# A change to a kernel

A Trainium2 kernel in raw Bass. Each change is traced through the code before it is run; then its result is given, and at the end why.

## The inputs

From the reference program:

~~~python
kernel_name = 'mk_lm_tower_d1_tok_ids512_r4_daef56'
~~~

The reference program's inputs, by name, type and shape:

~~~text
x: int32 [16, 256]
fside_BS_position: float32 [16, 256]
L0_tok_embeddings: float32 [3072, 128]
L0_tok_centers: float32 [3072]
L0_tok_log_variances: float32 [3072]
L0_attn_W_DQ: float32 [128, 64]
L0_attn_W_UQ: float32 [64, 256]
L0_attn_W_QR: float32 [64, 256]
L0_attn_W_DKV: float32 [128, 128]
L0_attn_W_UK: float32 [128, 64]
L0_attn_W_UV: float32 [128, 128]
L0_attn_W_KR: float32 [128, 64]
L0_attn_W_VR: float32 [128, 512]
L0_attn_W_O: float32 [512, 128]
L0_attn_q_ln_w: float32 [64]
L0_attn_kv_ln_w: float32 [128]
L0_attn_q_head_norm_w: float32 [64]
L0_attn_k_head_norm_w: float32 [64]
L0_ffn_w1: float32 [64, 128, 256]
L0_ffn_b1: float32 [64, 256]
L0_ffn_w2: float32 [64, 256, 128]
L0_ffn_b2: float32 [64, 128]
L0_ffn_router_w: float32 [128, 64]
L0_ffn_router_b: float32 [64]
~~~

## The kernel

This version passes the check below. Parts that the changes do not touch are left out, as marked.

~~~python
from contextlib import ExitStack
from dataclasses import dataclass
import numpy as np
import concourse.bass as bass
from concourse import mybir
F32 = mybir.dt.float32
F32R = mybir.dt.float32r
I32 = mybir.dt.int32
ACT = mybir.ActivationFunctionType
ALU = mybir.AluOpType
AX = mybir.AxisListType
P = 128
BATCH, SEQ, DIM = 16, 256, 128
TOKENS = BATCH * SEQ
TILES = TOKENS // P
# ... lines 16 to 27 left out
MASKED = -1.0e30
# ... lines 29 to 39 left out
BLOCKS = 24
HALVES = 2
SLOTS = 128
HALF_SLOTS = BLOCKS * SLOTS
HALF_TILES = TILES // HALVES
SLOT_TILES = HALVES * HALF_SLOTS // P
SPILL = HALVES * HALF_SLOTS
ROWS = SPILL + TOKENS
QUAD = 4
HRING = 3
LOADS_OF_HALF = HALF_SLOTS // P // QUAD
STORES_OF_HALF = LOADS_OF_HALF // HRING
# ... lines 52 to 54 left out
NH = HEADS + KV
LOW_AT, MIDDLE_AT, HIGH_AT = 34816, 53760, 135680
LATE_AT, TABLE_AT = 201984, 214272
def after(eng, sem, value):
    if not isinstance(value, int) or value > 0:
        eng.wait_ge(sem, value)
def hold(eng, sem, value):
    eng.wait_ge(sem, value)
    if not isinstance(value, int):
        eng.nop(nofuse=True)
def chain(eng, sem, done):
    count = [done]
    def mark(instruction):
        instruction.then_inc(sem, 1)
        count[0] = count[0] + 1
    def settle():
        hold(eng, sem, count[0])
    def link(instruction):
        mark(instruction)
        settle()
    return mark, settle, link
def chained(eng, sem, done):
    return chain(eng, sem, done)[2]
def repeat(eng, step, n, body=2):
# ... lines 79 to 85 left out
def lm_tower(nc, tok, pos, emb, centers, logvar, w_dq, w_uq, w_qr, w_dkv, w_uk, w_uv, w_kr, w_vr, w_o,
             q_ln, kv_ln, q_hn, k_hn, w1, b1, w2, b2, router_rev, router_b_rev, rope_cos, rope_sin, out):
    comb_rows = nc.dram_tensor("comb_rows", [EXPERTS, TOKENS], F32, kind="Internal").ap()
    by_slot = nc.dram_tensor("by_slot", [ROWS, P], F32, kind="Internal").ap()
    early_rows = nc.dram_tensor("early_rows", [HALF_SLOTS, DIM], F32, kind="Internal").ap()
    late_rows = nc.dram_tensor("late_rows", [HALF_SLOTS + TOKENS // HALVES, DIM], F32, kind="Internal").ap()
    mixed_rows = (early_rows, late_rows)
    with ExitStack() as whole:
        scattered = [whole.enter_context(nc.semaphore(f"scattered{k}")) for k in range(HALVES)]
        rows_back = [whole.enter_context(nc.semaphore(f"rows_back{q}")) for q in range(TILES // QUAD)]
        def keep(name, shape, dt=F32):
            return whole.enter_context(nc.sbuf_tensor(name, shape, dt))
        h = keep("h", [P, TILES, DIM])
        ident = keep("ident", [P, P])
# ... lines 100 to 102 left out
        ones = keep("ones", [P, P])
        with ExitStack() as attention:
            def part(name, shape, dt=F32):
                return attention.enter_context(nc.sbuf_tensor(name, shape, dt))
# ... lines 107 to 122 left out
            wsum = part("wsum", [P, TILES])
            rsum = part("rsum", [P, TILES])
            source = part("source", [P, TILES], I32)
            mixed = part("mixed", [P, HRING, QUAD, DIM])
            stored = [attention.enter_context(nc.semaphore(f"mixed_stored{k}")) for k in range(HRING)]
            w_loaded = attention.enter_context(nc.semaphore("w_loaded"))
            late_s = Place(nc, LATE_AT)("late_s", [P, SLOT_TILES // HALVES, P])
            late_in = [attention.enter_context(nc.semaphore(f"late_in{k}")) for k in range(LOADS_OF_HALF)]
            with ExitStack() as tower:
                flag = tower.enter_context(nc.sbuf_tensor("flag", [1, 1], I32))
                e = embed_buffers(nc, tower)
                npos = tower.enter_context(nc.sbuf_tensor("npos", [P, TILES], F32))
                def load_weights(sp):
                    return load_attention(sp, w, w_loaded, w_dq, w_uq, w_qr, w_dkv, w_uk, w_uv, w_kr, w_vr, w_o,
# ... lines 137 to 146 stand in the diff
                rms = mid.enter_context(nc.sbuf_tensor("rms", [P, TILES, NH], F32))
                qkn = mid.enter_context(nc.sbuf_tensor("qkn", [P, 2, NH, HD], F32))
                v_s = mid.enter_context(nc.sbuf_tensor("v_s", [P, 2, 2, KV * HD], F32))
                q_t = mid.enter_context(nc.sbuf_tensor("q_t", [P, 2, GROUP, P], F32))
                k_t = mid.enter_context(nc.sbuf_tensor("k_t", [P, 2, SEQ], F32))
                neg_max = mid.enter_context(nc.sbuf_tensor("neg_max", [P, 4, HEADS], F32))
                rowsum = mid.enter_context(nc.sbuf_tensor("rowsum", [P, 4, HEADS], F32))
                rinv = mid.enter_context(nc.sbuf_tensor("rinv", [P, 4, HEADS], F32))
                rms_ready = mid.enter_context(nc.semaphore("rms_ready"))
                res_added = mid.enter_context(nc.semaphore("res_added"))
                tile_copied = mid.enter_context(nc.semaphore("tile_copied"))
                low = Place(nc, LOW_AT)
                middle = Place(nc, MIDDLE_AT)
                high = Place(nc, HIGH_AT)
# ... lines 161 to 165 left out
                gelu_out = high("gelu_out", [P, 4, HIDDEN // P, GT])
                weighed = high("weighed", [P, 2, GT])
                y_sum = high("y_sum", [P, SWEEPS, GROUPS, GT])
                loader = ExpertLoads(f, comb_t, comb_rows, w1, b1, w2, b2)
# ... lines 170 to 177 stand in the diff
                route(block, router, qk_normed, y_ready, mv_copied, comb_t, comb_rows, f, loader)
                experts(nc, block, mid, middle, high, h, ident, x_hi, x_lo, f, loader, b_t, gelu_out, weighed, y_sum,
                        router, out)
def load_attention(sp, w, loaded, w_dq, w_uq, w_qr, w_dkv, w_uk, w_uv, w_kr, w_vr, w_o, q_ln, kv_ln, q_hn, k_hn,
                   rope_cos, rope_sin):
    def load(to, source):
        sp.dma_start(to, source).then_inc(loaded, 16)
# ... lines 185 to 212 left out
def embed_buffers(nc, ctx):
    def sb(name, shape):
        return ctx.enter_context(nc.sbuf_tensor(name, shape, F32))
# ... lines 216 to 220 left out
def slot_rows(half, i):
    first = half * HALF_SLOTS + i * QUAD * P
    return slice(first, first + QUAD * P)
def load_slots(sp, by_slot, half, gauss_s, slots_in):
    for i in range(LOADS_OF_HALF):
        sp.dma_start(gauss_s[:, i * QUAD:(i + 1) * QUAD, :],
                     by_slot[slot_rows(half, i), :].rearrange("(p s) d -> p s d", p=P)).then_inc(slots_in[i], 16)
def store_mixed(sp, mixed, rows, i, stored):
# ... lines 229 to 235 stand in the diff
        def sb(name, shape, dt=F32):
            return ctx.enter_context(nc.sbuf_tensor("b_" + name, shape, dt))
        def sem(name):
            handle = ctx.enter_context(nc.semaphore("b_" + name))
            numbers.append(handle.num)
            return handle
# ... lines 242 to 251 left out
        edge_diag = sb("edge_diag", [BLOCKS, 3, BLOCKS])
# ... lines 253 to 258 left out
        tokpos = sb("tokpos", [P, 3, TILES])
        own = sb("own", [P, BLOCKS, TILES])
# ... lines 261 to 273 left out
        top_a = sb("top_a", [P, QUAD, 8])
        top_b = sb("top_b", [P, TILES, 8])
# ... lines 276 to 281 stand in the diff
        gauss_s = sb("gauss_s", [P, SLOT_TILES // HALVES, P])
        gauss_t = sb("gauss_t", [P, 2, QUAD * P])
        ps_g = ctx.enter_context(nc.psum_tensor("b_ps_g", [P, 4, 512], F32))
        ps_a = ctx.enter_context(nc.psum_tensor("b_ps_a", [P, 512], F32))
        ps_b = ctx.enter_context(nc.psum_tensor("b_ps_b", [P, 512], F32))
        ps_turned = ctx.enter_context(nc.psum_tensor("b_ps_turned", [P, 512], F32))
# ... lines 288 to 301 left out
        edges_spread = sem("edges_spread")
# ... lines 303 to 306 left out
        counted = sem("counted")
# ... lines 308 to 315 left out
        slots_in = [sem(f"slots_in{k}") for k in range(LOADS_OF_HALF)]
        turned = sem("turned")
        copied = sem("copied")
# ... lines 319 to 324 stand in the diff
        def load_flag(eng, name):
            eng.wait_ge(flag_ready, 1)
            flag_of[name] = eng.value_load(flag[0:1, 0:1], min_val=0, max_val=P)
        block = ctx.enter_context(nc.Block(name="by_block"))
        bases_at = slice(0, BLOCKS * HALVES)
        edges_at = slice(bases_at.stop, bases_at.stop + 3 * BLOCKS)
        def of_tile(q, k):
            return ps_g[:, 2 * (q % 2) + k // 2, (k % 2) * 2 * P:(k % 2 + 1) * 2 * P]
        @block.sync
        def _(sp):
            sp.dma_start(tok_rows[:], tok.rearrange("b (t p) -> (b t) p", p=P)).then_inc(rows_in, 16)
            sp.dma_start(pos_rows[:], pos.rearrange("b (t p) -> (b t) p", p=P)).then_inc(rows_in, 16)
            sp.dma_start(tok_all[:], tok.rearrange("(a b) s -> a (b s)", a=1).broadcast_to([BLOCKS, TOKENS])
# ... lines 338 to 341 left out
            sp.dma_start(by_slot[0:SPILL, :].rearrange("(s p) d -> p s d", p=P),
                         zeros[:].unsqueeze(1).broadcast_to([P, SLOT_TILES, P])).then_inc(cleared, 16)
            sp.dma_start(table[:], emb.rearrange("(c p) d -> p c d", p=P)).then_inc(table_in, 16)
            load_weights(sp)
            for to, row in ((e["cent"], centers), (e["neg_prec"], logvar)):
                sp.dma_start(to[:], row.rearrange("(a n) -> a n", a=1).broadcast_to([P, CENTERS])
                             ).then_inc(wide_in, 16)
            sp.dma_start(mixed_rows[1][HALF_SLOTS:, :].rearrange("(t p) d -> p t d", p=P),
                         zeros[:].unsqueeze(1).broadcast_to([P, HALF_TILES, P])).then_inc(spare_cleared, 16)
            sp.wait_ge(scattered[0], 16 * HALF_TILES)
            load_slots(sp, by_slot, 0, gauss_s, slots_in)
# ... lines 353 to 360 stand in the diff
        def _(pool):
            pool.memset(ident[:], 0.0).then_inc(consts, 1)
            pool.memset(ones[:], 1.0).then_inc(consts, 1)
            pool.memset(zeros[:], 0.0).then_inc(consts, 1)
            pool.iota(block_col[:], pattern=[[0, 1]], base=0, channel_multiplier=1,
# ... lines 366 to 371 left out
            pool.affine_select(out=ident[:], in_=ident[:], compare_op=ALU.not_equal, fill=1.0, base=0,
                               pattern=[[-1, P]], channel_multiplier=1).then_inc(masks, 1)
            pool.affine_select(out=earlier[:], in_=ones[:], compare_op=ALU.is_gt, fill=0.0, base=0,
                               pattern=[[1, P]], channel_multiplier=-1).then_inc(masks, 1)
            pool.affine_select(out=goes_on[:].rearrange("p b (a t) -> p (b a) t", a=HALVES),
                               in_=ones[:, 0:1].unsqueeze(2).broadcast_to([P, BLOCKS * HALVES, HALF_TILES]),
                               compare_op=ALU.is_gt, fill=0.0, base=0,
                               pattern=[[0, BLOCKS * HALVES], [1, HALF_TILES]],
                               channel_multiplier=0).then_inc(masks, 1)
# ... lines 381 to 386 stand in the diff
                pool.wait_ge(chosen, t + 1)
                pool.indirect_dma_start(by_slot, bass.IndirectOffsetOnAxis(ap=dest[:, t:t + 1], axis=0),
                                        gauss[:, t, :], None).then_inc(scattered[t // HALF_TILES], 16)
            pool.drain()
            load_flag(pool, "pool")
        @block.scalar
        def _(act):
            act.wait_ge(blocks_in, 32)
            act.activation(block_exp[:], blocks[:, 1, :], ACT.Exp, scale=-1.0).then_inc(block_expd, 1)
            def squares(q):
                act.wait_ge(gathered, q + 1)
                if q >= 2:
                    act.wait_ge(z_ready, q - 1)
                for k in range(QUAD):
                    t = q * QUAD + k
                    last = act.activation(square[:, q % 2, k, :], of_tile(q, k)[:, 0:P], ACT.Square,
                                          bias=npos[:, t:t + 1])
                last.then_inc(squared, 1)
            def exponentials(q):
                act.wait_ge(z_ready, q + 1)
                act.activation(gauss[:, q * QUAD:(q + 1) * QUAD, :], z[:, q % 2], ACT.Exp).then_inc(gauss_ready, 1)
            def copy_turned(i):
                act.wait_ge(turned, i + 1)
                if i >= 2:
                    act.wait_ge(mixed_ready, i - 1)
                act.activation(gauss_t[:, i % 2], ps_turned[:], ACT.Copy).then_inc(copied, 1)
            def copy_mixed(i):
                act.wait_ge(mixed_ready, i + 1)
                if i >= HRING:
                    act.wait_ge(stored[i % HRING], 16 * (i // HRING))
                act.activation(mixed[:, i % HRING].rearrange("p s d -> p (s d)"), ps_mixed[:], ACT.Copy
# ... lines 418 to 430 stand in the diff
            load_flag(act, "act")
        @block.vector
        def _(dve):
            mark, settle, link = chain(dve, step_done, 0)
            def over_blocks(of_tiles):
                return of_tiles.unsqueeze(1).broadcast_to([P, BLOCKS, TILES])
            def over_tiles(of_blocks):
                return of_blocks.unsqueeze(2).broadcast_to([P, BLOCKS, TILES])
# ... lines 439 to 445 left out
            dve.scalar_tensor_tensor(out=abs_rows[:], in0=tok_f[:], scalar=CHR_JUMP, in1=pos_rows[:],
                                     op0=ALU.mult, op1=ALU.add).then_inc(abs_ready, 1)
# ... lines 448 to 450 left out
            dve.scalar_tensor_tensor(out=first_rows[:], in0=tok_f[:], scalar=float(SLOTS), in1=low_f[:],
                                     op0=ALU.mult, op1=ALU.add).then_inc(first_ready, 1)
# ... lines 453 to 457 left out
            dve.tensor_scalar(npos[:], ps_a[:, TILES:2 * TILES], -1.0, None, ALU.mult).then_inc(npos_ready, 1)
# ... lines 459 to 473 left out
            dve.tensor_reduce(counts[:], own[:].rearrange("p b (a t) -> p (b a) t", a=HALVES), AX.X, ALU.add
                              ).then_inc(counted, 1)
# ... lines 476 to 497 left out
            link(dve.tensor_tensor(slot[:], slot[:], spill[:], ALU.add))
            dve.tensor_copy(dest[:], slot[:])
            for k in range(HALVES):
                half = slice(k * HALF_TILES, (k + 1) * HALF_TILES)
                last = dve.tensor_scalar(source[:, half], slot[:, half], float(-k * HALF_SLOTS), float(HALF_SLOTS - 1),
# ... lines 503 to 508 stand in the diff
                    dve.wait_ge(gauss_ready, q - 1)
                for k in (0, 2):
# ... lines 511 to 524 left out
                for k in tiles:
                    t = q * QUAD + k
                    dve.scalar_tensor_tensor(out=gauss[:, t, :], in0=z[:, b, k, :],
# ... lines 528 to 543 stand in the diff
                                          op1=ALU.max))
            dve.tensor_reduce(doubts[:], doubt[:], AX.X, ALU.max).then_inc(doubts_ready, 1)
            dve.wait_ge(chosen, TILES)
            link(dve.reciprocal(rsum[:], wsum[:]))
# ... lines 548 to 551 left out
        def _(pe):
# ... lines 553 to 557 left out
            pe.transpose(ps_a[:, 2 * TILES:3 * TILES], first_rows[:], ident[0:TILES, 0:TILES]).then_inc(pos_turned, 1)
# ... lines 559 to 564 left out
                    last = pe.matmul(of_tile(q, k), is_block[:, t * P:(t + 1) * P],
                                     blocks[:].rearrange("b a j -> b (a j)"), start=True, stop=True)
                last.then_inc(gathered, 1)
            pe.wait_ge(blocks_ready, 1)
            gather(0)
            pe.wait_ge(edges_ready, 1)
            pe.matmul(ps_b[:, edges_at], ones[0:BLOCKS, :], edge_diag[:].rearrange("b a c -> b (a c)"), start=True,
                      stop=True).then_inc(edges_spread, 1)
            pe.wait_ge(counted, 1)
            pe.matmul(ps_b[:, bases_at], earlier[:], counts[:], start=True, stop=True).then_inc(based, 1)
            for q in range(1, QUADS):
                gather(q)
            def turn(i):
# ... lines 578 to 582 left out
            def mix(i):
                pe.wait_ge(copied, i + 1)
                after(pe, mixed_copied, i)
                for s in range(QUAD):
                    last = pe.matmul(ps_mixed[:, s * DIM:(s + 1) * DIM], gauss_t[:, i % 2, s * P:(s + 1) * P],
                                     table[:, i * QUAD + s, :], start=True, stop=True)
                last.then_inc(mixed_ready, 1)
            pe.wait_ge(table_in, 16)
            turn(0)
            for i in range(LOADS_OF_HALF):
                if i + 1 < LOADS_OF_HALF:
                    turn(i + 1)
                else:
                    pe.wait_ge(doubts_ready, 1)
                    pe.matmul(ps_a[0:1, 3 * TILES:3 * TILES + 1], doubts[:], ones[:, 0:1], start=True, stop=True
                              ).then_inc(flag_summed, 1)
                mix(i)
# ... lines 600 to 606 stand in the diff
    with ExitStack() as ctx:
        def sb(name, shape, dt=F32):
            return ctx.enter_context(nc.sbuf_tensor("g_" + name, shape, dt))
        def sem(name):
            return signals.enter_context(nc.semaphore("g_" + name))
# ... lines 612 to 616 left out
        wsum = sb("wsum", [P, RING])
        rsum = sb("rsum", [P, RING])
# ... lines 619 to 632 left out
        rows_out = sem("rows_out")
        def engine_program(eng, name, body):
            with eng.If(flag_of[name] > 0):
# ... lines 636 to 642 stand in the diff
                if in_range(t, TILES):
                    after(act, chosen, t - (RING - 1))
                    act.activation(z[:, r, :], cent[:], ACT.Square, bias=npos[:, bass.ds(t, 1)]).then_inc(squared, 1)
# ... lines 646 to 649 left out
            def copy_out(t, k):
                if in_range(t, TILES):
                    act.wait_ge(turned, t * PARTS + (k + 1))
                    after(act, product, (t - 1) * PARTS + (k + 1))
                    act.activation(gauss_t[:, k], ps_t[k][:], ACT.Copy).then_inc(copied, 1)
# ... lines 655 to 659 left out
            def body(act):
                act.activation(neg_prec[:], neg_prec[:], ACT.Exp, scale=-1.0).then_inc(prec_exp, 1)
                repeat(act, step, TILES, RING)
# ... lines 663 to 671 stand in the diff
            def step(t, r):
# ... lines 673 to 684 stand in the diff
            def select(t, r):
                link = chained(dve, sel_step, t * 5)
                hold(dve, gauss_ready, t + 1)
# ... lines 688 to 696 left out
            def step(t, r):
# ... lines 698 to 700 left out
                if in_range(done, TILES):
                    link = chained(dve, fin_step, done)
                    link(dve.reciprocal(rsum[:, ro:ro + 1], wsum[:, ro:ro + 1]))
                    dve.wait_ge(product, (done + 1) * PARTS)
                    dve.tensor_scalar(h[:, done, :], ps_h[:, ro % 2, 0:DIM], rsum[:, ro:ro + 1], None, ALU.mult
                                      ).then_inc(tile_done, 1)
# ... lines 707 to 712 stand in the diff
                dve.tensor_scalar(neg_prec[:], neg_prec[:], -0.5, None, ALU.mult).then_inc(prec, 1)
                repeat(dve, step, TILES, RING)
# ... lines 715 to 717 left out
        @block.tensor
        def _(pe):
# ... lines 720 to 739 left out
                    multiply(t - 1, (r - 1) % 2, k)
            def body(pe):
# ... lines 742 to 754 stand in the diff
    RES_COLS = C_COLS - C_KR
    KR_AT, RES_AT = slice(0, KV * DR), slice(KV * DR, RES_COLS)
    KV_COLS = KV * (DN + HD)
    SS_KV, SS_Q = 2 * P, 2 * P + QUAD
    with ExitStack() as ctx:
        def sb(name, shape, dt=F32):
            return ctx.enter_context(nc.sbuf_tensor("p_" + name, shape, dt))
        def sem(name):
            return signals.enter_context(nc.semaphore("p_" + name))
# ... lines 764 to 822 left out
        def both(n):
            first = tile_of(n)
# ... lines 825 to 827 left out
        def square(act, n):
            if in_range(n, TILES):
                act.wait_ge(roped, n + 2)
                after(act, head_sums, n - 2)
                act.activation(sq[:, n % 4:n % 4 + 2], qk[:, both(n)], ACT.Square).then_inc(squared, 2)
# ... lines 833 to 841 left out
        def head_means(dve, q):
            if in_range(q, QUADS):
                b = q % 2
                dve.wait_ge(head_sums, (q + 1) * QUAD)
                dve.scalar_tensor_tensor(out=hs[:, b, :, 0:HEADS], in0=hs[:, b, :, 0:HEADS], scalar=1.0 / HD,
                                         in1=eps_q[:, b].unsqueeze(2).broadcast_to([P, QUAD, HEADS]),
                                         op0=ALU.mult, op1=ALU.add)
                dve.tensor_scalar(hs[:, b, :, HEADS:NH], hs[:, b, :, HEADS:NH], 1.0 / HD, RMS_EPS, ALU.mult,
                                  ALU.add).then_inc(hs_ready, 1)
        def head_rms(dve, q):
            if in_range(q, QUADS):
                dve.wait_ge(h_rooted, q + 1)
# ... lines 854 to 873 stand in the diff
                if in_range(q, QUADS):
                    act.wait_ge(var_ready, q + 1)
                    act.activation(x_root[:, q % 2], var_eps[:, q % 2], ACT.Sqrt).then_inc(x_rooted, 1)
            def norm_x(q):
                if in_range(q, QUADS):
                    act.wait_ge(ln_ready, q + 1)
                    after(act, x_turned, q)
                    for k in range(QUAD):
                        last = act.activation(xn[:, k, :], h[:, q * QUAD + k, :], ACT.Identity,
                                              scale=rstd[:, q % 2, k:k + 1], bias=shift[:, q % 2, k:k + 1])
                    last.then_inc(x_normed, 1)
            def copy_x(q):
                if in_range(q, QUADS):
                    act.wait_ge(x_turned, q + 1)
                    act.activation(x_t[:, q % 2], ps_xkv[:], ACT.Copy).then_inc(x_copied, 1)
            def copy_c(q):
                if in_range(q, QUADS):
                    act.wait_ge(c_ready, q + 1)
                    after(act, ss_ready, q)
                    act.activation(ckv_sq[:], ps_xkv[:], ACT.Square)
                    act.activation(cq_sq[:], ps_cqs[:, 0:2 * P], ACT.Square)
                    act.activation(cq_t[:, q % 2], ps_cqs[:, 0:2 * P], ACT.Copy)
                    act.activation(ckv_t[:, q % 2], ps_xkv[:], ACT.Copy).then_inc(c_copied, 1)
            def root_kv(q):
                if in_range(q, QUADS):
                    act.wait_ge(kv_mean_ready, q + 1)
                    act.activation(kv_root[:], kv_mean[:], ACT.Sqrt).then_inc(kv_rooted, 1)
            def copy_tile(n):
                if in_range(n, TILES):
# ... lines 903 to 909 left out
                    act.wait_ge(res_added, n + 1)
                    act.activation(qk[:, t, HEADS:NH, 0:DN], k_nope, ACT.Copy, scale=rms_of)
                    act.activation(qk[:, t, HEADS:NH, DN:HD], k_rope, ACT.Copy)
                    act.activation(v_all[:, t, :], ps_rkv[:, b, RES_COLS:RES_COLS + KV_COLS][:, V_AT], ACT.Copy,
                                   scale=rms_of).then_inc(tile_copied, 1)
            def copy_late_turned(i):
                act.wait_ge(late_turned, i + 1)
                if i >= 2:
                    act.wait_ge(late_mixed, i - 1)
                act.activation(late_t[:, i % 2], ps_q[:, 1 + i % 2, :], ACT.Copy).then_inc(late_t_copied, 1)
            def copy_late_mixed(i):
                act.wait_ge(late_mixed, i + 1)
                act.wait_ge(stored[i % HRING], 16 * (STORES_OF_HALF + i // HRING))
                act.activation(mixed[:, i % HRING].rearrange("p s d -> p (s d)"), ps_rkv[:, 1 + i % 2, :], ACT.Copy
                               ).then_inc(late_copied, 1)
# ... lines 925 to 941 stand in the diff
                copy_c(s)
                root_heads(act, s - 2)
                copy_tile(first + 2)
                copy_tile(first + 3)
                root_x(s + 2)
                copy_x(s + 1)
# ... lines 948 to 952 left out
        def _(dve):
            mark, settle, link = chain(dve, dve_step, 0)
            def statistics(q):
                if in_range(q, QUADS):
                    b, at = q % 2, slice(q * QUAD, (q + 1) * QUAD)
                    dve.wait_ge(rows_back[q], 16 * QUAD)
# ... lines 959 to 985 left out
            def residual(n):
                if in_range(n, TILES):
                    t = tile_of(n)
                    dve.wait_ge(products, n + 1)
                    dve.scalar_tensor_tensor(out=h[:, t, :], in0=h[:, t, :], scalar=rsum[:, t:t + 1],
                                             in1=ps_rkv[:, n % SLOTS_OF, RES_AT], op0=ALU.mult, op1=ALU.add
                                             ).then_inc(res_added, 1)
            def rotate(n):
                if in_range(n, TILES):
# ... lines 995 to 999 left out
                    dve.wait_ge(tile_copied, n + 2)
# ... lines 1001 to 1005 left out
                    dve.tensor_tensor(pair[:, :, :, DN:HD], turned_cos[:], turned_sin[:], ALU.add).then_inc(roped, 2)
# ... lines 1007 to 1011 left out
            dve.wait_ge(w_loaded, 16 * LOADS_OF_ATTENTION)
# ... lines 1013 to 1028 left out
            for s in range(1, QUADS + 1):
                first = (s - 1) * QUAD
# ... lines 1031 to 1046 left out
        def _(pe):
            pe.wait_ge(w_loaded, 16 * LOADS_OF_ATTENTION)
# ... lines 1049 to 1052 left out
            def turn_late(i):
                pe.wait_ge(late_in[i], 16)
                after(pe, late_t_copied, i - 1)
                for s in range(QUAD):
                    last = pe.transpose(ps_q[:, 1 + i % 2, s * P:(s + 1) * P], late_s[:, i * QUAD + s, :], ident[:])
                last.then_inc(late_turned, 1)
            def mix_late(i):
                pe.wait_ge(late_t_copied, i + 1)
                after(pe, late_copied, i - 1)
                for s in range(QUAD):
# ... lines 1063 to 1068 stand in the diff
                                 stop=(j == GROUP - 1))
            last.then_inc(m_ready, 1)
            def turn_x(q):
                if in_range(q, QUADS):
                    pe.wait_ge(x_normed, q + 1)
                    after(pe, c_copied, q)
                    for k in range(QUAD):
                        last = pe.transpose(ps_xkv[:, k * P:(k + 1) * P], xn[:, k, :], ident[:])
                    last.then_inc(x_turned, 1)
            def latents(q):
                if in_range(q, QUADS):
                    pe.wait_ge(x_copied, q + 1)
                    after(pe, kv_mean_ready, q)
                    for g in range(2):
                        pe.matmul(ps_cqs[g * LQ:(g + 1) * LQ, 0:2 * P], w["latent"][:, C_Q:C_KV],
                                  x_t[:, q % 2, g * 2 * P:(g + 1) * 2 * P], start=True, stop=True)
                    pe.matmul(ps_xkv[:], w["latent"][:, C_KV:C_KR], x_t[:, q % 2], start=True, stop=True
                              ).then_inc(c_ready, 1)
            def sums(q):
                if in_range(q, QUADS):
                    pe.wait_ge(c_copied, q + 1)
                    for k in range(QUAD):
                        pe.matmul(ps_cqs[:, SS_KV + k:SS_KV + k + 1], ckv_sq[:, k * P:(k + 1) * P], ones[:, 0:1], start=True, stop=True)
                    for k in range(2):
                        last = pe.matmul(ps_cqs[:, SS_Q + k:SS_Q + k + 3:2], cq_sq[:, k * P:(k + 1) * P], halves[:],
                                         start=True, stop=True)
                    last.then_inc(ss_ready, 1)
            def pair(n):
                if in_range(n, TILES):
                    b = n // QUAD % 2
                    if n == 0:
                        pe.wait_ge(w_ready, 1)
                        pe.wait_ge(late_copied, LOADS_OF_HALF)
# ... lines 1102 to 1108 left out
                    for m in range(2):
                        k, slot = ORDER[(n + m) % QUAD], (n + m) % SLOTS_OF
                        at = slice(k * P, (k + 1) * P)
                        pe.matmul(ps_rkv[:, slot, 0:RES_COLS], x_t[:, b, at], w["latent"][:, W_RES], start=True,
# ... lines 1113 to 1126 stand in the diff
                pair(first + 2)
                sums(s)
                turn_x(s + 1)
        def last_head_sums(dve):
            sum_up(dve, TILES - 2)
            head_means(dve, QUADS - 1)
# ... lines 1133 to 1137 left out
def attend(nc, block, signals, h, ident, causal, w_out, k_scale, qk, v_all, rms, rms_ready, res_added, tile_copied, qkn, v_s, q_t,
# ... lines 1139 to 1142 left out
    with ExitStack() as ctx:
        def sb(name, shape, dt=F32):
            return ctx.enter_context(nc.sbuf_tensor(name, shape, dt))
        def sem(name):
            return signals.enter_context(nc.semaphore(name))
# ... lines 1148 to 1173 left out
        mixed = sem("mixed")
# ... lines 1175 to 1192 left out
        def _(act):
# ... lines 1194 to 1199 left out
            def copy_p(u, r, k):
                if in_range(u, UNITS):
                    act.wait_ge(p_turned, blocks_before(u, r) + k + 1)
                    act.activation(p_t[:, k], ps_p[:], ACT.Copy).then_inc(p_copied, 1)
# ... lines 1204 to 1519 left out
def routing(nc, signals, sb, lasting, ps_x, ps_l, ps_c, h, ident, ones_row, router_rev, router_b_rev, mv, rstd, x_hi,
            x_lo, comb_t, y_sum, f, b_t):
    QT = GT // P
    QUADS = TILES // QT
# ... lines 1524 to 1526 left out
    def sem(name):
        return signals.enter_context(nc.semaphore(name))
# ... lines 1529 to 1543 left out
    low = lasting("low", [P, QT, 8])
# ... lines 1545 to 1623 left out
    def copy_x(act, q):
        if in_range(q, QUADS):
            b = q % 2
            act.wait_ge(turned, q + 1)
            after(act, x_used, q - 1)
            act.activation(x_s[:, b], ps_x[b], ACT.Copy).then_inc(x_copied, 1)
            act.activation(x_hi[:, cols(q)], ps_x[b], ACT.Copy).then_inc(hi_ready, 1)
# ... lines 1631 to 1677 left out
    def choose_round(dve, q, n):
        taken, op = ROUNDS_OF_CHOICE[n]
        before = q * (2 * len(ROUNDS_OF_CHOICE) + 2)
        source = left if taken else neg_p(q)
# ... lines 1682 to 1697 left out
        before = q * (2 * rounds + 2)
# ... lines 1699 to 1713 left out
    def turn_x(pe, q):
        if in_range(q, QUADS):
            if q < ON_VECTOR:
                pe.wait_ge(normed, q + 1)
            else:
                pe.wait_ge(normed_late, q - ON_VECTOR + 1)
            after(pe, hi_ready, q - 1)
            for k in range(QT):
                last = pe.transpose(ps_x[q % 2][:, k * P:(k + 1) * P], xn[:, q % XN, k, :], ident[:])
            last.then_inc(turned, 1)
# ... lines 1724 to 1845 left out
def expert_buffers(nc, ctx, low, high):
    def sem(name):
        return ctx.enter_context(nc.semaphore(name))
# ... lines 1849 to 1859 left out
        "rows_out": sem("rows_out"),
# ... lines 1861 to 1894 left out
def experts(nc, block, signals, middle, high, h, ident, x_hi, x_lo, f, loader, b_t, gelu_out, weighed, y_sum, router,
            out):
    LAG = 4
    RING = LAG
# ... lines 1899 to 1907 left out
    with ExitStack() as ctx:
        def sem(name):
            return signals.enter_context(nc.semaphore(name))
# ... lines 1911 to 1926 left out
        stored = sem("stored")
# ... lines 1928 to 2045 left out
        def _(dve):
            def weigh(w, i, r):
                s, g, k = i * BODY + r, r % GROUPS, r // GROUPS
                S = w * STEPS + s
# ... lines 2050 to 2201 left out
~~~

## The check

Each version is built for the chip and then run in the instruction-level simulator with its race detector on. The run must end, and the outputs must be finite and agree with the reference within bounds. A version can fail by a data race, a semaphore race, a deadlock, NaN or inf, wrong values, a read of memory that it has not written, or a refusal by the build. The simulator fills memory that was never written with NaN and refuses most reads of bytes that still belong to an earlier tile.

## Change 1, to the kernel above

~~~diff
--- before.py
+++ after.py
@@ -137,10 +137,10 @@
                                           q_ln, kv_ln, q_hn, k_hn, rope_cos, rope_sin)
                 spent, flag_of = embed_by_block(nc, tok, pos, centers, logvar, emb, e, ident, ones, ones_row, causal,
                                                 npos, wsum, rsum, source, flag, by_slot, mixed, mixed_rows, stored,
-                                                scattered, late_s, late_in, load_weights)
+                                                scattered, load_weights)
                 block = attention.enter_context(nc.Block(name="tower"))
-                embed_general(nc, block, attention, e, h, ident, npos, wsum, rsum, source, mixed_rows, stored, flag_of,
-                              spent)
+                embed_general(nc, block, attention, e, h, ident, npos, wsum, rsum, source, mixed_rows, stored,
+                              rows_back, flag_of, spent)
             with ExitStack() as mid:
                 qk = mid.enter_context(nc.sbuf_tensor("qk", [P, TILES, NH, HD], F32))
                 v_all = mid.enter_context(nc.sbuf_tensor("v_all", [P, TILES, KV * HD], F32))
@@ -170,8 +170,8 @@
                 def make_router(ps_x, ps_l, ps_c):
                     return routing(nc, mid, Place(nc, middle.at), high, ps_x, ps_l, ps_c, h, ident, ones_row,
                                    router_rev, router_b_rev, mv, rstd, x_hi, x_lo, comb_t, y_sum, f, b_t)
-                last_heads = front(nc, block, mid, h, ident, ones, w, w_loaded, wsum, rsum, source, late_s, late_in,
-                                   e["table"], mixed, mixed_rows, stored, rows_back, qk, v_all, rms, rms_ready, res_added, tile_copied)
+                last_heads = front(nc, block, mid, h, ident, ones, w, w_loaded, wsum, rsum, source, by_slot, scattered,
+                                   late_s, late_in, e["table"], mixed, mixed_rows, stored, rows_back, qk, v_all, rms, rms_ready, res_added, tile_copied)
                 router, qk_normed, y_ready, mv_copied = attend(
                     nc, block, mid, h, ident, causal, w["out"], w["k_scale"], qk, v_all, rms, rms_ready, res_added,
                     tile_copied, qkn, v_s, q_t, k_t, neg_max, rowsum, rinv, mv, make_router, *last_heads)
@@ -229,7 +229,7 @@
     sp.dma_start(rows[slot_rows(0, i), :].rearrange("(p s) d -> p s d", p=P), mixed[:, i % HRING]
                  ).then_inc(stored[i % HRING], 16)
 def embed_by_block(nc, tok, pos, centers, logvar, emb, e, ident, ones, ones_row, causal, npos, wsum, rsum, source, flag,
-                   by_slot, mixed, mixed_rows, stored, scattered, late_s, late_in, load_weights):
+                   by_slot, mixed, mixed_rows, stored, scattered, load_weights):
     QUADS = TILES // QUAD
     table = e["table"]
     with ExitStack() as ctx:
@@ -276,6 +276,7 @@
         gauss = sb("gauss", [P, TILES, P])
         far = sb("far", [P, BLOCKS, TILES])
         beyond = sb("beyond", [P, BLOCKS, TILES])
+        edges_all = sb("edges_all", [P, 3 * BLOCKS])
         nearest = sb("nearest", [P, TILES])
         doubt = sb("doubt", [P, TILES])
         doubts = sb("doubts", [P, 1])
@@ -319,6 +320,9 @@
         mixed_ready = sem("mixed_ready")
         mixed_copied = sem("mixed_copied")
         doubts_ready = sem("doubts_ready")
+        edges_copied = sem("edges_copied")
+        far_step = sem("far_step")
+        far_ready = sem("far_ready")
         flag_summed = sem("flag_summed")
         flag_ready = sem("flag_ready")
         flag_of = {}
@@ -353,8 +357,6 @@
             for i in range(LOADS_OF_HALF):
                 sp.wait_ge(mixed_copied, i + 1)
                 store_mixed(sp, mixed, mixed_rows[0], i, stored)
-            sp.wait_ge(scattered[1], 16 * HALF_TILES)
-            load_slots(sp, by_slot, 1, late_s, late_in)
             sp.wait_ge(spare_cleared, 16)
             sp.wait_ge(wide_in, 32)
         @block.gpsimd
@@ -381,6 +383,20 @@
             pool.memset(ones_row[:], 1.0).then_inc(consts, 1)
             pool.affine_select(out=causal[:], in_=zeros[:], compare_op=ALU.is_ge, fill=MASKED, base=0,
                                pattern=[[-1, P]], channel_multiplier=1).then_inc(masks, 1)
+            mark, settle, link = chain(pool, far_step, 0)
+            low, high, weakest = (edges_all[:, k * BLOCKS:(k + 1) * BLOCKS].unsqueeze(2)
+                                  .broadcast_to([P, BLOCKS, TILES]) for k in range(3))
+            position = tokpos[:, 1, :].unsqueeze(1).broadcast_to([P, BLOCKS, TILES])
+            pool.wait_ge(edges_copied, 1)
+            pool.wait_ge(counted, 1)
+            pool.tensor_tensor(far[:], low, position, ALU.subtract)
+            link(pool.tensor_tensor(beyond[:], position, high, ALU.subtract))
+            link(pool.tensor_tensor(far[:], far[:], beyond[:], ALU.max))
+            link(pool.tensor_scalar(far[:], far[:], 0.0, None, ALU.max))
+            link(pool.tensor_tensor(far[:], far[:], far[:], ALU.mult))
+            mark(pool.tensor_tensor(far[:], far[:], weakest, ALU.mult))
+            link(pool.tensor_scalar(beyond[:], own[:], MASKED, None, ALU.mult))
+            pool.tensor_tensor(far[:], far[:], beyond[:], ALU.add).then_inc(far_ready, 1)
             pool.wait_ge(cleared, 16)
             pool.wait_ge(dest_ready, 1)
             for t in range(TILES):
@@ -418,13 +434,16 @@
                                ).then_inc(mixed_copied, 1)
             act.wait_ge(npos_ready, 1)
             squares(0)
-            for q in range(QUADS):
-                if q + 1 < QUADS:
-                    squares(q + 1)
-                else:
-                    copy_turned(0)
+            act.wait_ge(edges_spread, 1)
+            act.activation(edges_all[:], ps_b[:, edges_at], ACT.Copy).then_inc(edges_copied, 1)
+            for q in range(QUADS - 1):
+                squares(q + 1)
                 exponentials(q)
-            for i in range(LOADS_OF_HALF):
+            copy_turned(0)
+            copy_turned(1)
+            copy_mixed(0)
+            exponentials(QUADS - 1)
+            for i in range(1, LOADS_OF_HALF):
                 if i + 1 < LOADS_OF_HALF:
                     copy_turned(i + 1)
                 copy_mixed(i)
@@ -503,6 +522,9 @@
                                          ALU.add, ALU.min)
             last.then_inc(dest_ready, 1)
             for q in range(QUADS):
+                if q == 1:
+                    dve.wait_ge(far_ready, 1)
+                    mark(dve.tensor_reduce(nearest[:], far[:].rearrange("p b t -> p t b"), AX.X, ALU.max))
                 b, tiles = q % 2, range(QUAD)
                 dve.wait_ge(squared, q + 1)
                 if q >= 2:
@@ -528,16 +550,6 @@
                                              scalar=top_b[:, t, TOPK - 9:TOPK - 8], in1=gauss[:, t, :],
                                              op0=ALU.is_ge, op1=ALU.mult, accum_out=wsum[:, t:t + 1]
                                              ).then_inc(chosen, 1)
-            dve.wait_ge(edges_spread, 1)
-            low, high, weakest = (over_tiles(ps_b[:, edges_at][:, k * BLOCKS:(k + 1) * BLOCKS]) for k in range(3))
-            position = over_blocks(tokpos[:, 1, :])
-            dve.tensor_tensor(far[:], low, position, ALU.subtract)
-            link(dve.tensor_tensor(beyond[:], position, high, ALU.subtract))
-            link(dve.tensor_tensor(far[:], far[:], beyond[:], ALU.max))
-            link(dve.scalar_tensor_tensor(out=far[:], in0=far[:], scalar=0.0, in1=far[:], op0=ALU.max, op1=ALU.mult))
-            link(dve.tensor_tensor(far[:], far[:], weakest, ALU.mult))
-            link(dve.scalar_tensor_tensor(out=far[:], in0=own[:], scalar=MASKED, in1=far[:], op0=ALU.mult, op1=ALU.add))
-            link(dve.tensor_reduce(nearest[:], far[:].rearrange("p b t -> p t b"), AX.X, ALU.max))
             link(dve.tensor_tensor(nearest[:], nearest[:], top_b[:, :, TOPK - 8], ALU.max))
             link(dve.tensor_tensor(doubt[:], nearest[:], top_b[:, :, TOPK - 9], ALU.is_ge))
             link(dve.scalar_tensor_tensor(out=doubt[:], in0=held[:], scalar=1.0, in1=doubt[:], op0=ALU.is_lt,
@@ -600,7 +612,11 @@
             load_flag(pe, "pe")
     assert numbers == list(range(numbers[0], numbers[-1] + 1))
     return range(numbers[0], numbers[-1] + 1), flag_of
-def embed_general(nc, block, signals, e, h, ident, npos, wsum_out, rsum_out, source, mixed_rows, stored, flag_of, spent):
+def gather_rows(pool, h, t, source, mixed_rows, rows_back):
+    pool.indirect_dma_start(h[:, t, :], None, mixed_rows[t // HALF_TILES],
+                            bass.IndirectOffsetOnAxis(ap=source[:, t:t + 1], axis=0)).then_inc(rows_back[t // QUAD], 16)
+def embed_general(nc, block, signals, e, h, ident, npos, wsum_out, rsum_out, source, mixed_rows, stored, rows_back, flag_of,
+                  spent):
     RING = 4
     PC = CHUNKS // PARTS
     cent, neg_prec, table = (e[k] for k in ("cent", "neg_prec", "table"))
@@ -636,7 +652,7 @@
                 for k in range(HRING):
                     eng.wait_ge(stored[k], 16 * STORES_OF_HALF)
                 body(eng)
-                eng.wait_ge(rows_out, 32)
+                eng.wait_ge(rows_out, 16)
         @block.scalar
         def _(act):
             def square(t, r):
@@ -663,9 +679,8 @@
                 for t in range(TILES, TILES + 3):
                     step(t, t % RING)
                 act.wait_ge(tile_done, TILES)
-                for k, first in ((0, 0), (1, HALF_SLOTS)):
-                    act.dma_start(mixed_rows[k][first:first + HALF_TILES * P, :].rearrange("(t p) d -> p t d", p=P),
-                                  h[:, k * HALF_TILES:(k + 1) * HALF_TILES, :]).then_inc(rows_out, 16)
+                act.dma_start(mixed_rows[1][HALF_SLOTS:, :].rearrange("(t p) d -> p t d", p=P),
+                              h[:, HALF_TILES:, :]).then_inc(rows_out, 16)
             engine_program(act, "act", body)
         @block.gpsimd
         def _(pool):
@@ -673,12 +688,14 @@
                 pool.wait_ge(squared, t + 1)
                 pool.tensor_tensor(z[:, r, :], z[:, r, :], neg_prec[:], ALU.mult).then_inc(z_ready, 1)
             def body(pool):
-                for k, first in ((0, 0), (1, HALF_SLOTS)):
-                    pool.iota(source[:, k * HALF_TILES:(k + 1) * HALF_TILES], pattern=[[P, HALF_TILES]], base=first,
-                              channel_multiplier=1)
+                pool.iota(source[:, HALF_TILES:], pattern=[[P, HALF_TILES]], base=HALF_SLOTS, channel_multiplier=1)
                 pool.wait_ge(prec, 1)
                 repeat(pool, step, TILES, RING)
             pool.sem_clear(spent)
+            for k in range(HRING):
+                pool.wait_ge(stored[k], 16 * STORES_OF_HALF)
+            for t in range(HALF_TILES):
+                gather_rows(pool, h, t, source, mixed_rows, rows_back)
             engine_program(pool, "pool", body)
         @block.vector
         def _(dve):
@@ -707,6 +724,8 @@
                 if not isinstance(t, int) or t >= 3:
                     hold(dve, tile_done, t - 2)
             def body(dve):
+                for q in range(HALF_TILES // QUAD):
+                    dve.wait_ge(rows_back[q], 16 * QUAD)
                 dve.memset(wsum_out[:], 1.0)
                 dve.memset(rsum_out[:], 1.0)
                 dve.wait_ge(prec_exp, 1)
@@ -742,13 +761,12 @@
                 repeat(pe, step, TILES, RING)
                 step(TILES, 0)
             engine_program(pe, "pe", body)
-def front(nc, block, signals, h, ident, ones, w, w_loaded, wsum, rsum, source, late_s, late_in, table, mixed,
-          mixed_rows, stored, rows_back, qk, v_all, rms, rms_ready, res_added, tile_copied):
+def front(nc, block, signals, h, ident, ones, w, w_loaded, wsum, rsum, source, by_slot, scattered, late_s, late_in,
+          table, mixed, mixed_rows, stored, rows_back, qk, v_all, rms, rms_ready, res_added, tile_copied):
     QUADS = TILES // QUAD
     ORDER = (0, 2, 1, 3)
     SLOTS_OF = 3
     AHEAD = 3
-    LATE_BEHIND = LOADS_OF_HALF - 2
     half = DR // 2
     K_NOPE, V_AT = slice(0, KV * DN), slice(KV * DN, KV * (DN + HD))
     W_RES = slice(C_KR, C_COLS)
@@ -854,20 +872,19 @@
                 dve.reciprocal(rms[:, q * QUAD:(q + 1) * QUAD, :], h_root[:]).then_inc(rms_ready, 1)
         @block.sync
         def _(sp):
+            sp.wait_ge(scattered[1], 16 * HALF_TILES)
+            load_slots(sp, by_slot, 1, late_s, late_in)
             for i in range(LOADS_OF_HALF):
                 sp.wait_ge(late_copied, i + 1)
                 store_mixed(sp, mixed, mixed_rows[1], i, stored)
         @block.gpsimd
         def _(pool):
-            for t in range(TILES):
-                if t % HALF_TILES == 0:
-                    for k in range(HRING):
-                        pool.wait_ge(stored[k], 16 * STORES_OF_HALF * (t // HALF_TILES + 1))
-                if t % QUAD == 0 and t // QUAD >= AHEAD:
+            for k in range(HRING):
+                pool.wait_ge(stored[k], 16 * STORES_OF_HALF * HALVES)
+            for t in range(HALF_TILES, TILES):
+                if t % QUAD == 0:
                     pool.wait_ge(kv_mean_ready, t // QUAD - AHEAD + 1)
-                pool.indirect_dma_start(h[:, t, :], None, mixed_rows[t // HALF_TILES],
-                                        bass.IndirectOffsetOnAxis(ap=source[:, t:t + 1], axis=0)
-                                        ).then_inc(rows_back[t // QUAD], 16)
+                gather_rows(pool, h, t, source, mixed_rows, rows_back)
         @block.scalar
         def _(act):
             def root_x(q):
@@ -925,17 +942,24 @@
             act.activation(warm[:], wsum[:, 0:1], ACT.Sqrt)
             copy_late_turned(0)
             for i in range(LOADS_OF_HALF):
-                if i == LATE_BEHIND:
+                if i + 1 < LOADS_OF_HALF:
+                    copy_late_turned(i + 1)
+                copy_late_mixed(i)
+                if i == 1:
                     root_x(0)
                     norm_x(0)
-                if i + 1 < LOADS_OF_HALF:
-                    copy_late_turned(i + 1)
-                if i == LOADS_OF_HALF - 1:
+                if i == 2:
                     copy_x(0)
-                copy_late_mixed(i)
-            root_x(1)
-            norm_x(1)
-            for s in range(QUADS + 1):
+                if i == 3:
+                    copy_c(0)
+                if i == 4:
+                    root_x(1)
+                    norm_x(1)
+            copy_x(1)
+            root_kv(0)
+            root_x(2)
+            norm_x(2)
+            for s in range(1, QUADS + 1):
                 first = (s - 1) * QUAD
                 copy_tile(first)
                 copy_tile(first + 1)
@@ -1063,6 +1087,7 @@
                     last = pe.matmul(ps_rkv[:, 1 + i % 2, s * DIM:(s + 1) * DIM], late_t[:, i % 2, s * P:(s + 1) * P],
                                      table[:, i * QUAD + s, :], start=True, stop=True)
                 last.then_inc(late_mixed, 1)
+            turn_late(0)
             pe.wait_ge(vr_copied, 1)
             for j in range(GROUP):
                 last = pe.matmul(ps_rkv[:, 0, 0:DIM], vr_t[:, j, :], w["out"][:, j, :], start=(j == 0),
@@ -1113,14 +1138,18 @@
                                   stop=True)
                         pe.matmul(ps_rkv[:, slot, RES_COLS:RES_COLS + KV_COLS], ckv_t[:, b, at], w["kv"][:],
                                   start=True, stop=True).then_inc(products, 1)
-            turn_late(0)
             for i in range(LOADS_OF_HALF):
                 if i + 1 < LOADS_OF_HALF:
                     turn_late(i + 1)
-                else:
+                mix_late(i)
+                if i == 2:
                     turn_x(0)
-                mix_late(i)
-            for s in range(QUADS + 1):
+                if i == 3:
+                    latents(0)
+                if i == 4:
+                    sums(0)
+            turn_x(1)
+            for s in range(1, QUADS + 1):
                 first = (s - 1) * QUAD
                 pair(first)
                 latents(s)
~~~

### Trace

1. The hunks, in order.
- Call sites: `late_s, late_in` leave `embed_by_block`; `rows_back` enters `embed_general`; `by_slot, scattered` enter `front`.
- `embed_by_block`: new `edges_all` [P,72] and semaphores `edges_copied`, `far_step`, `far_ready`.
- SP: the wait on `scattered[1]` and the six late loads leave the block.
- Pool: computes `far` and `beyond` before the scatters.
- ACT: copies `ps_b[:, edges_at]` and reorders `copy_turned`, `copy_mixed` and `exponentials(7)`.
- DVE: reduces `far` at q=1; the old tail is removed.
- `embed_general`: Pool gathers tiles 0..15 before its If; the general path stores only the second half; `rows_out` goes to 16; DVE waits on `rows_back[0..3]`.
- `front`: SP does the late loads; Pool gathers 16..31; ACT and PE interleave quads 0 and 1 with the late mixing.

2. Constants. `HALF_SLOTS` = 3072, `LOADS_OF_HALF` = 6, `STORES_OF_HALF` = 2, `HALF_TILES` = 16, `QUADS` = 8. `edges_all` holds 72 fp32, 288 bytes. The whole allocation cannot be formed and the growth is small.

3. Pool operands: are they legal? `edges_all`, `tokpos`, `own`, `far` and `beyond` are all `sb` tensors, so no PSUM operand reaches Pool; the edges arrive through the ACT copy. `edges_all` is written before `edges_copied`. `own` is read by the DVE reduction that raises `counted`, so it is complete by then. The old tail read the same `own` later, so its final value is the intended one unless lines 476 to 497 change it; they are left out.

4. Pool chain. `far` is written without a mark, then `link(beyond)` waits for 1. The Trainium skill (GPSIMD reference) says consecutive Pool instructions are no barrier between cores, but each core takes its own 16 partitions in order, and completion needs all eight. Completion of the second therefore covers the first. Next come 2 (max), 3 (clamp), 4 (square), a mark to 5 and a link to 6. The final add reads `far` (5) and `beyond` (6), both settled. The arithmetic is max(distance,0)² × weakest + own × MASKED, as before.

5. DVE at q=1: can it block? `far_ready` needs `edges_copied`, which needs `squares(0)`, hence `gathered` 1 and `edges_spread`. PE issues both before `counted`, and DVE raises `counted` before the loop. No cycle. `nearest` is marked on `step_done`; the next use is the link after eight quads. `top_b` already serves as a scalar inside the loop. Whether a settle lies between is in the omitted lines 511 to 524.

6. `ps_b` is one bank of 512 fp32. ACT now reads `edges_at` (48..119). PE issues `pe.wait_ge(counted, 1)` and writes `bases_at` (0..47) of the same bank. Can these meet? Columns differ, so no byte is shared, but the skill's PSUM page keys collisions by bank and quadrant. No wait orders the ACT copy before that matmul, nor before the DVE read of the bases. In time, ACT has four 128-column squares, then a 72-column copy, more than a microsecond; `counted` follows a 768-element DVE reduction, plus whatever makes `own`. If `edges_ready` precedes that work, the copy may end first. The place of `edges_ready` is left out. This stays an open risk, not a certain failure.

7. ACT order in the first block. `exponentials(6)`, then `copy_turned(0)` needs `scattered[0]` = 256, hence `chosen` 16, hence only the first four quads. PE issues turn(0), turn(1), mix(0). `copy_turned(1)` needs `turned` 2, and turn(1) needs the first copy. `copy_mixed(0)` needs mix(0). None needs `exponentials(7)`. PE waits on `doubts_ready` only at i=5, when ACT has issued `exponentials(7)`. This closes.

8. The removed wait on `scattered[1]`. The scatters read `gauss` and `dest`, block-local buffers, and no printed semaphore wait now covers scatters 16..31 before the block closes. `pool.drain()` follows them. Who reuses those bytes? The qk and `v_all` region opens first in `mid`. Its writes come from `copy_tile`, behind `late_copied` 6, which is behind `late_in`, which is behind `scattered[1]`. DVE's `statistics(0)`, which writes p_ buffers, itself waits only on `rows_back[0]`. If NH·HD is 640, qk takes 81920 bytes, exactly `HIGH_AT - MIDDLE_AT` = 135680 − 53760. The p_ buffers then begin past `v_all` and the rest, near 167000, whereas `gauss` precedes `gauss_s` (12288 bytes), `gauss_t` and the far buffers. An overlap of early p_ writes with `gauss` looks unlikely, though the full layout is left out.

9. Early gathers. Pool waits `stored[k]` ≥ 32, and two stores on each of three semaphores give 32. `source[:, 0:16]` was written in the earlier block and is capped at 3071, inside `early_rows`. Each `rows_back[0..3]` reaches 64. `h` is a whole-kernel buffer, so no block-local buffer shares it.

10. General path. DVE waits for 64 on quads 0..3 before overwriting `h`. ACT stores 2048 rows at 3072 of `late_rows`, which has 5120. One DMA gives 16, matching `wait_ge(rows_out, 16)`. The iota writes columns 16..31 only, while early gathers read 0..15. `spent` excludes `scattered` and `rows_back`, so their values survive the clear.

11. SP in `front`. The late load waits for `scattered[1]` = 256 and fills `late_s`, 12288 bytes at 201984, ending at 214272 = `TABLE_AT`. PE waits on `late_in[i]`. `copy_late_mixed(0)` needs `stored[0]` 32; `copy_late_mixed(3)` needs 48, raised by the late store of slot 0. Pool's wait is 64, total.

12. PE and ACT in `front`.
- i=1: ACT runs root and norm 0, with statistics from early rows.
- i=2: PE turn_late(3), mix_late(2), turn_x(0); ACT copies 3, mixed 2, x 0.
- i=3: PE latents(0); ACT copy_c(0) after mixed 3.
- i=4: PE sums(0); ACT root and norm 1, with `x_turned` 1 met.
- Then turn_x(1) needs `x_normed` 2 and `c_copied` 1, both issued.
- Pairs start at s=1 with `late_copied` 6.
ACT now roots kv 0 before x 2. A cycle needs DVE to wait on `x_rooted` 3 before `kv_mean_ready` 1; that order is in omitted lines. Pool's gate for quad 4 is `kv_mean_ready` 2, while quads 0..3 need none.

13. `turn_late(0)` ahead of `vr_copied`: it writes `ps_q[:, 1]`, and the vr product uses `ps_rkv[:, 0]`. The vr transposes' bank is left out. The late scheme starting at bank 1 in both tensors suggests bank 0 is theirs, which leaves `turn_late(0)` clear.

14. Weighing. No wrong count, missing writer or cycle is shown. The riskiest new access is the ACT read of `ps_b` beside the bases matmul: only the time needed to reach `counted` keeps it apart, with no semaphore. A bank conflict is the leading failure if that risk materialises. The forecast is a pass, with moderate confidence.

Verdict before the run: it passes the check (chance of passing: 60 in 100).

### Result

The version was refused by the build.

~~~text
AssertionError: tensor_tensor on nc.gpsimd: max with in0 dt.float32, in1 dt.float32 and out dt.float32 has no Pool-engine datapath: with a floating-point out the Pool engine runs only pow, or add, subtract and mult on floating-point inputs (neuron-cc: NCC_IBIR766 "the Pool engine only supports pow/add/subtract/mult for float TensorTensor", or NCC_IXCG966 / NCC_IXCG083 when in0 is a 32- or 64-bit integer); use nc.vector.tensor_tensor
  line 2228, in kernel: lm_tower(nc, *args, out)
  line 138, in lm_tower: spent, flag_of = embed_by_block(nc, tok, pos, centers, logvar, emb, e, ident, ones, ones_row, causal,
  line 362, in embed_by_block: @block.gpsimd
  line 394, in _: link(pool.tensor_tensor(far[:], far[:], beyond[:], ALU.max))
~~~

## Trying a fix

The build refuses `tensor_tensor` on `nc.gpsimd`: with floating-point data Pool has only pow, add, subtract and mult, and NCC_IBIR766 is the code named for that. The innermost frame, line 394 in `_`, is `link(pool.tensor_tensor(far[:], far[:], beyond[:], ALU.max))`. The change brought it in when it moved the distance arithmetic from DVE to Pool. Step 3 of the trace checked operand memories, not operations. The other printed Pool `tensor_tensor` calls use subtract, mult or add. A repair that keeps the work on Pool has to supply max(far, beyond, 0) without a two-tensor max. With r = max(beyond, 0), it equals max(far − r, 0) + r, whatever the order of `low` and `high`. Returning the max to DVE would add handshakes and undo part of the move.

~~~diff
--- before.py
+++ after.py
@@ -392,6 +392,8 @@
             pool.tensor_tensor(far[:], low, position, ALU.subtract)
             link(pool.tensor_tensor(beyond[:], position, high, ALU.subtract))
-            link(pool.tensor_tensor(far[:], far[:], beyond[:], ALU.max))
+            link(pool.tensor_scalar(beyond[:], beyond[:], 0.0, None, ALU.max))
+            link(pool.tensor_tensor(far[:], far[:], beyond[:], ALU.subtract))
             link(pool.tensor_scalar(far[:], far[:], 0.0, None, ALU.max))
+            link(pool.tensor_tensor(far[:], far[:], beyond[:], ALU.add))
             link(pool.tensor_tensor(far[:], far[:], far[:], ALU.mult))
             mark(pool.tensor_tensor(far[:], far[:], weakest, ALU.mult))
~~~

Every printed Pool `tensor_tensor` is now subtract, add or mult, and each new dependency is settled by `link`; the chain counts itself, and no buffer is added. When at most one distance is positive, the result is unrounded by the extra steps. The max against a constant in `tensor_scalar` is not what the message refuses, but is untested. The refusal may have hidden the unordered `ps_b` accesses. A pass is slightly favoured. Chance of passing: 57 in 100.

The patched version failed with a data race.

~~~text
PsumBankConflict: PSUM bank conflict (core 0): Activation READ(b_ps_b) and the earlier PE WRITE(b_ps_b) both use PSUM bank 5, partitions 0-31, and nothing orders them: the earlier instruction is PE instruction #9 and engine Activation is only synchronized with PE instructions through #8. Two engines may not access one 2048-byte PSUM bank within the same 32-partition quadrant at the same time, reads included and whether or not their bytes overlap (here partitions 0-127 on PE and 0-127 on Activation): the bank is one single-ported RAM per partition and the hardware does not arbitrate. On trn2 the NEFF runs to completion and NRT reports TRAINIUM_NC_ERROR_TYPE_PSUM_COLLISION (NRT_EXEC_COMPLETED_WITH_ERR, code 1004), a colliding read can return corrupted data and a colliding Activation or DVE write is mostly dropped; measured for every pairing of a PE write, an Activation read or write and a DVE read or write in one block, clean across quadrants and across banks. Order the two with a semaphore wait, or put them on different banks. (neuron-cc's scheduler fences such pairs, in a pass concou
~~~

### A second try, on top of the first

The first refusal is gone; the build now passes and a fault it hid shows. Bank 5 holds `b_ps_b`. PE instruction #9 writes it, and the later Activation read is synchronized with PE only through #8. The copy to `edges_all` is the printed ACT read of `ps_b`. It waits for `edges_spread`, raised by the edges matmul, so #9 is very likely the next PE write there: the matmul into `bases_at`, which waits only for `counted`. The columns differ, but the Trainium skill's PSUM page counts a bank and quadrant as one. Step 6 named this pair as an open risk; the change's ACT copy created it. The matmul must wait for `edges_copied`. Delaying the copy behind `based` would order those two as well, but would leave the copy unordered with the DVE read of the bases and would hold Pool's arithmetic behind the bases. The message's end is cut.

~~~diff
--- before.py
+++ after.py
@@ -586,4 +586,5 @@
                       stop=True).then_inc(edges_spread, 1)
             pe.wait_ge(counted, 1)
+            pe.wait_ge(edges_copied, 1)
             pe.matmul(ps_b[:, bases_at], earlier[:], counts[:], start=True, stop=True).then_inc(based, 1)
             for q in range(1, QUADS):
~~~

The copy's increment now precedes the bases matmul, and readers that follow `based` are ordered behind it too. The copy needs `npos_ready`, `gathered` 1 and `edges_spread`; PE issues the last two before the new wait, and `npos_ready` comes from DVE before `counted`, so no cycle shows. What remains is whatever lay behind this conflict, such as bank order in the left-out part of `front`. A pass is more likely than not. Chance of passing: 68 in 100.

The patched version passed the check.

The run confirms both hunks together: the form without a two-tensor max builds, its `tensor_scalar` maxes against 0.0 included, and the wait orders the ACT copy before the bases matmul. The first hunk without the second built and then failed with the bank conflict; the second was not run without the first, and the patched version was not run on a chip. Taking #9 as the bases matmul rested on left-out lines, as "very likely" says; the pass bears it out. The patch cures both faults. It keeps the distance work on Pool, at two more settled Pool instructions, and holds that matmul and the PE work after it until the copy is done.

## Why change 1 failed

The first message supplies the deciding rule: an operation that one engine accepts for a dtype need not exist on another. Before change 1 the max ran as `dve.tensor_tensor`, where the build accepted it.

As to the bank conflict, before the change the edges were read by DVE, after its loop over the quads; the early reader on ACT is new.

On a chip. The build refuses this version, so no program exists and nothing reaches a chip.

The trace in hindsight. Step 3 stopped short. It asked "are they legal?" and tested only memory and who writes the bytes. Step 4 then walked the chain, naming "(max)", without asking whether Pool has that operation for float32. The diff shows the engine change from `dve.tensor_tensor` to `pool.tensor_tensor`, with `sb` defaulting to `F32`, so the operation needed its own check or an open mark.

Step 6 found a real gap and called it "an open risk, not a certain failure", leaning on estimated durations, which are no ordering. Step 14 ranked this risk first, yet still forecast a pass and missed the refusal.

To carry over. When a change moves elementwise work from the Vector engine to Pool, check each instruction's ALU operation together with its dtypes, since float `tensor_tensor` on Pool takes only pow, add, subtract and mult. Where two engines access one PSUM bank in the same quadrant with nothing to order them, do not close the question on estimated durations.
